# A change to a kernel

A Trainium2 kernel in raw Bass. Each change is traced through the code before it is run; then its result is given, and at the end why.

## The inputs

From the reference program:

~~~python
kernel_name = 'mk_decoder_preln_d1_seqx_r4_0c82c5'
~~~

The reference program's inputs, by name, type and shape:

~~~text
x: float32 [16, 128, 256]
ctx_1024: float32 [16, 128, 256]
mask_1x1xSxS2_bk0: bool [1, 1, 128, 128]
L0_attn_W_Q: float32 [16, 64, 256]
L0_attn_b_Q: float32 [16, 64]
L0_attn_W_K: float32 [16, 64, 256]
L0_attn_b_K: float32 [16, 64]
L0_attn_W_V: float32 [16, 64, 256]
L0_attn_b_V: float32 [16, 64]
L0_attn_W_O: float32 [16, 256, 64]
L0_attn_b_O: float32 [256]
L0_xattn_Wq: float32 [256, 256]
L0_xattn_bq: float32 [256]
L0_xattn_Wk: float32 [256, 256]
L0_xattn_bk: float32 [256]
L0_xattn_Wv: float32 [256, 256]
L0_xattn_bv: float32 [256]
L0_xattn_Wo: float32 [256, 256]
L0_xattn_bo: float32 [256]
L0_ffn_gate_w: float32 [8, 256]
L0_ffn_gate_b: float32 [8]
L0_ffn_rms_w: float32 [8]
L0_ffn_w1: float32 [8, 256, 512]
L0_ffn_b1: float32 [8, 512]
L0_ffn_w2: float32 [8, 512, 256]
L0_ffn_b2: float32 [8, 256]
~~~

## The kernel

This version passes the check below. Parts that the changes do not touch are left out, as marked.

~~~python
from collections import namedtuple
from contextlib import ExitStack
import concourse.bass as bass
# ... lines 4 to 9 stand in the diff
AX = mybir.AxisListType
P = 128
D = 256
KD = D // P
GROUPS = 4
TILES = 4
GT = TILES * P
QUADS = 16
PERIOD = QUADS
# ... lines 19 to 21 left out
EXPERTS, HID = 8, 512
MCH = EXPERTS * HID // P
EARLY = 9
PIECE = 512
# ... lines 26 to 30 left out
BQ2, BV2, B1 = 24, 26, 28
BK2 = B1 + MCH
NBIAS = BK2 + 2
Count = namedtuple("Count", "credit per")
def nth(count, ph, g, i):
    return count.credit + GROUPS * sum(count.per[:ph]) + g * count.per[ph] + i + 1
# ... lines 37 to 39 left out
SPLIT = Count(0, (8, 2, 0))
SPLIT_F2 = Count(2, (8, 2, 0))
# ... lines 42 to 48 left out
OPROJ = Count(2, (8, 2, 0))
# ... lines 50 to 52 left out
MSTEP = Count(0, (0, 0, MCH))
MSTEP_F2 = Count(2, (0, 0, MCH))
MSTEP_F4 = Count(4, (0, 0, MCH))
# ... lines 56 to 68 left out
def ring(ph, g, n):
    return (QUADS * (GROUPS * ph + g) + n) % RING
def build(nc, x, ctxT, mask, pieces, gateT, biases, rows, out):
    with ExitStack() as ctx:
        def sb(name, shape, dt):
            return ctx.enter_context(nc.sbuf_tensor(name, shape, dt))
        def bank(name):
            return ctx.enter_context(nc.psum_tensor(name, [P, 512], F32))
        def sem(name):
            return ctx.enter_context(nc.semaphore(name))
        arena = sb("arena", [P, MCH * 2 * PIECE], F32R)
# ... lines 80 to 94 left out
        AT = region(2048).rearrange("p (r s c) -> p r s c", r=2, s=2)
        assert work == MCH * 2 * PIECE
        KS = arena[0:96, 4096:12288].rearrange("p (r u h t) -> p r u h t", r=2, u=4, h=2)
        QS = arena[0:96, 12288:16384].rearrange("p (r u t) -> p r u t", r=2, u=4)
        PT = sb("PT", [P, 2, 2, 512], F32R)
        XT = sb("XT", [P, 2, KD, GT], F32R)
        qkv = sb("qkv", [P, 4096], F32)
        V = qkv[:, 0:2048].rearrange("p (r t h c) -> p r t h c", r=2, t=TILES, h=4)
        LT = qkv[0:2 * EXPERTS, 0:GT]
        K = qkv[:, 2048:3072].rearrange("p (r c) -> p r c", r=2)
        Q = qkv[:, 3072:4096].rearrange("p (r c) -> p r c", r=2)
        gate = sb("gate", [P, KD, 2, EXPERTS], F32R)
        probs = sb("probs", [P, RING, 512], F32)
        xs = sb("xs", [P, GROUPS * TILES, D], F32)
        xn = sb("xn", [P, TILES, D], F32)
        craw = sb("craw", [P, KD * GT], F32)
        yo = craw[:, :].rearrange("p (t d) -> p t d", t=TILES)
        wst = sb("wst", [P, 4, PIECE], F32)
        V2 = wst[:, :, :].rearrange("p t (u c) -> p t u c", u=8)
        ident = sb("ident", [P, P], F32)
        bias = sb("bias", [P, NBIAS], F32)
        rowc = sb("rowc", [P, 2 * D + 2 * EXPERTS], F32)
# ... lines 117 to 124 stand in the diff
        rinv = sb("rinv", [P, 4, 4], F32)
        st = sb("st", [P, TILES, 6], F32)
        mv = sb("mv", [P, TILES, 2], F32)
        ve = sb("ve", [P, TILES], F32)
        rstd = sb("rstd", [P, TILES], F32)
        shift = sb("shift", [P, TILES], F32)
        lg = sb("lg", [P, 5, TILES * EXPERTS], F32)
        gs = sb("gs", [P, 8, TILES], F32)
        oraw = sb("oraw", [P, 2, 512], F32)
        opart = sb("opart", [P, 512], F32)
        early = (craw[:, 0:PIECE], craw[:, PIECE:2 * PIECE], opart[:, :])
        b2raw = sb("b2raw", [EXPERTS, D], F32)
        b2half = sb("b2half", [EXPERTS, 2, D], F32R)
        ones = sb("ones", [P, P], F32R)
        stage = nc.dram_tensor("stage", (2, 2, P, GT), F32, kind="Internal").ap()
        A0, A1, S0, S1, T, O, Y0, Y1 = (bank(n) for n in ("A0", "A1", "S0", "S1", "T", "O", "Y0", "Y1"))
        S, Y = (S0, S1), (Y0, Y1)
        H = (A0, A1, S0, S1)
# ... lines 143 to 153 left out
        out_dma = sem("out_dma")
        ready = sem("ready")
        ready_v = sem("ready_v")
# ... lines 157 to 173 left out
        o_hi = sem("o_hi")
        o_lo = sem("o_lo")
        v_zero = sem("v_zero")
        oproj = sem("oproj")
# ... lines 178 to 190 left out
        y_read = sem("y_read")
# ... lines 192 to 204 left out
        lt_copy = sem("lt_copy")
        lg_ps = sem("lg_ps")
        lg_v = sem("lg_v")
        lg_a = sem("lg_a")
# ... lines 209 to 215 stand in the diff
        kq_in = [sem("kq_in0"), sem("kq_in1")]
        kq_first = sem("kq_first")
        k_first = [sem("k_first_hi"), sem("k_first_lo")]
        sp_gate = sem("sp_gate")
# ... lines 220 to 236 left out
        XT1 = ((3, 4), (2, 3))
        ALL = tuple(range(TILES))
        STATS1 = ({0: ALL}, {-6: ALL[:2], -5: ALL[2:]})
        STATS_PARTED = {-8: ALL[:2], -7: ALL[2:]}
# ... lines 241 to 247 stand in the diff
        HALF_AT = {0: 0, 4: 1}
        CROSS = ((0, 1), (0, 0), (1, 0), (1, 1))
        def opening(g):
            return isinstance(g, int) and g == 0
# ... lines 252 to 259 left out
        def steps(name, ph, g, v, lag=0):
            v -= lag
            ahead = ph == 2 or ph == 1 and g > 0
            if name == "exp":
# ... lines 264 to 269 left out
                return [(q,)] if 0 <= q < QUADS else []
            if name in ("quad", "cross", "even", "odd"):
# ... lines 272 to 274 left out
                return [(q,)] if wanted and 0 <= q < QUADS else []
            if name in ("qk", "v"):
# ... lines 277 to 283 left out
                if name == "qk" and isinstance(g, int) and g == 1 and v in KEYS_SECOND:
# ... lines 285 to 293 left out
            if name == "proj":
                q = v - SCORES[ph]
                if ph == 0:
                    return [(q // 2, (2 * (q % 2), 2 * (q % 2) + 1))] if 0 <= q < QUADS else []
                late = not (isinstance(g, int) and g == GROUPS - 1)
                return {9: [(0, (0, 1))], 10: [(0, (2, 3))], 16 + late: [(1, (0, 1))],
                        17 + late: [(1, (2, 3))]}.get(q, [])
            if name == "bias":
                at = BIAS_AT[0 if ph == 0 else 1 if g < GROUPS - 1 else 2]
                return [(at.index(v + lag),)] if v + lag in at else []
            if name == "residual":
                at = QUADS - 1 if ph == 0 else RESIDUAL1[g == GROUPS - 1]
# ... lines 306 to 318 left out
                return [] if v not in tiles else [()] if name == "aggr" else [(tiles[v],)]
# ... lines 320 to 324 left out
            if name == "aggr":
                second = ph == 1 and isinstance(g, int) and g == 1
# ... lines 327 to 343 left out
        def run(order, does, ph, g, earlier, slots=PERIOD, later=()):
            skip = SKIP if ph == 1 and opening(g) else 0
            for n in range(skip, slots):
# ... lines 347 to 353 left out
                for name, what, lags in order[kind if kind < len(order) else 0]:
                    for p, gg, v in [(*e, n - skip + (i + 1) * PERIOD) for i, e in reversed([*enumerate(earlier)])] \
                            + [(ph, g, n)] + [(*e, n - PERIOD + (SKIP if e == (1, 0) else 0)) for e in later]:
                        if p < 2 or name in ("stats", "aggr", "norm", "xt0", "xt1"):
# ... lines 358 to 376 left out
        LEAD = len(FIRST_EXPERTS)
        UP_AHEAD = {5: (0,), 8: (1,), 11: (2,), 12: (3,), 14: (4,), 16: (5,)}
        GELU_AHEAD = (0, 1)
        LOW_AHEAD = (0, 1)
        def last_part(ph, g):
            return ph == 2 or ph == 1 and g == GROUPS - 1
        def hid(m):
            return probs[:, ring(1, GROUPS - 1, QUADS - RING + m % 4), :]
        def raw_expert(m):
            return early[m % 3] if m < EARLY else wst[:, m % 4, :]
        def v2(job):
            return V2[:, 2 * job:2 * job + 2, :, :].rearrange(
                "p t u (h c) -> p (t u) h c", h=4)[:, :, 0:4:3, :]
        def bank1(g, i):
            return (A0, A1)[(i + (g == 0)) % 2]
        def v2_raw(g, job):
# ... lines 393 to 416 left out
        def acc_v(g, job):
            if opening(g) and job == 1:
                return O[:, 0:D]
            return A1[:, D:2 * D] if opening(g) and job == 3 else A1[:, 0:D]
# ... lines 421 to 450 left out
        DVE_ORDER = (
            (("inverse", "odd", (0, 0)), ("probs", "odd", (1, 0)), ("xp", "xp_out", (0, 0)),
             ("qk", "q_out", (0, 0)), ("max", "even", (0, 0)), ("out", "odd", (1, 0)),
             ("inverse", "even", (0, 0)), ("out_low", "odd", (1, 0)), ("residual", "residual", (3, 6)),
             ("stats", "stats", (0, 0)), ("aggr", "aggr", (0, 0)), ("norm", "norm", (0, 0))),
            (("probs", "cross", (0, 4)), ("inverse", "cross", (0, 2)), ("out", "cross", (0, 5)),
             ("max", "cross", (0, 0)), ("xt1", "xt1_out", (0, 0)),
             ("qk", "q_out", (0, 0)), ("xt0", "xt0_out", (0, 0)), ("stats", "stats", (0, 0)),
             ("aggr", "aggr", (0, 0)), ("norm", "norm", (0, -1)), ("residual", "residual", (3, 6))),
            (("xt1", "xt1_out", (0, 0)), ("qk", "q_out", (0, 0)),
             ("stats", "stats", (0, 0)), ("aggr", "aggr", (0, 0)), ("norm", "norm", (0, 0)),
             ("xt0", "xt0_out", (0, 0))),
            (("inverse", "cross", (0, 2)), ("out", "cross", (0, 5)), ("probs", "cross", (0, 4)),
             ("max", "cross", (0, 0)), ("qk", "q_out", (0, 0)),
             ("residual", "residual", (3, 6)), ("stats", "stats", (0, 0)), ("aggr", "aggr", (0, 0)),
             ("norm", "norm", (0, -1))),
            (("probs", "odd", (1, 0)), ("out", "odd", (1, 0)), ("out_low", "odd", (1, 0)),
             ("max", "cross", (0, 0)), ("stats", "stats", (0, 0))),
            (("max", "even", (0, 0)), ("qk", "q_out", (0, 0)), ("inverse", "even", (0, 0))),
            (("probs", "odd", (1, 0)), ("max", "even", (0, 0)), ("out", "odd", (1, 0)),
             ("inverse", "even", (0, 0)), ("out_low", "odd", (1, 0)), ("stats", "stats", (0, 0))),
# ... lines 472 to 478 stand in the diff
             ("ctx", "ctx", (0, 0))),
            (("aggr", "aggr", (0, 0)),),
            (("normalise", "quad", (1, 2)), ("out_hi", "cross", (0, 5)), ("out_low", "cross", (0, 6)),
             ("bias", "bias", (3, 6)), ("ctx", "ctx", (0, 0)), ("aggr", "aggr", (0, 0))),
# ... lines 483 to 488 left out
        def _(sp):
            def tokens(g):
                sp.dma_start(xs[:, TILES * g:TILES * (g + 1), :], x[g]).then_inc(x_in, 16)
            def context(g):
                sp.dma_start(craw[:, :].rearrange("p (k t) -> p k t", k=KD),
                             ctxT[g]).then_inc(c_in, 16)
            for t in range(2):
                sp.dma_start(xs[:, t:t + 1, :], x[0][:, t:t + 1, :]).then_inc(x_tile[t], 16)
            for i in range(4):
                sp.dma_start(wst[:, i, :], pieces[w_piece(i)]).then_inc(w_in[i], 16)
            for j in range(4, N1 + N2):
                weight_ready(sp, j - 4)
                sp.dma_start(wst[:, j % 4, :], pieces[w_piece(j)]).then_inc(w_in[j % 4], 16)
                if 6 <= j < 5 + GROUPS:
                    tokens(j - 5)
                if j == 10:
                    context(0)
            def first_experts():
                sp.wait_ge(c_lo, nth(CTX, 1, GROUPS - 1, 0))
                for m in range(3):
                    sp.dma_start(raw_expert(m), pieces[N1 + N2 + m]).then_inc(w_in[m], 16)
            def experts(g):
                for j in range(4):
                    m = 4 * g + j
                    if isinstance(g, int) and m < 3:
                        continue
                    if isinstance(g, int) and m == EARLY:
                        sp.wait_ge(pv_ps, nth(SLOT_F2, 1, GROUPS - 1, QUADS - 1))
                    if not isinstance(g, int) or m >= EARLY:
                        sp.wait_ge(e_split, m - 3)
                    elif m >= 3:
                        sp.wait_ge(e_split, m - 2)
                    sp.dma_start(raw_expert(m) if isinstance(g, int) else wst[:, j, :],
                                 pieces[N1 + N2 + m]).then_inc(w_in[j], 16)
            def stack_free(g, r):
                if opening(g):
                    if r:
                        sp.wait_ge(oproj, nth(OPROJ, 0, GROUPS - 1, CHUNKS1 - 1))
                    else:
                        sp.wait_ge(k_zero, 2)
                        sp.wait_ge(qk_ps, nth(QK, 0, GROUPS - 1, 15))
                else:
                    sp.wait_ge(scores_ps, nth(SLOT, 1, g, 8 * r + 7 - QUADS))
            def stage_keys(g, r):
                sp.wait_ge(qk_lo, nth(QK_F1, 1, g, CROSS.index((r, 1))))
                if g > 0:
                    sp.wait_ge(*((kq_in[1], KQ_IN[1] * g) if r else (kq_first, KQ_FIRST * g)))
                for s in range(2):
                    sp.dma_start(stage[r, s], KP[:, r, s, :].bitcast(F32)).then_inc(k_staged[r], 16)
            def stack_keys(g, r):
                if g == 0 and r == 1:
                    sp.wait_ge(k_zero, 4)
                else:
                    stack_free(g, r)
                sp.wait_ge(k_staged[r], keys_staged(r, g + 1))
                for i, s in enumerate((0, 1, 0)):
                    for h in range(2):
                        sp.dma_start(KS[32 * i + 16 * h:32 * i + 16 * h + 16, r, :, h, :].bitcast(F32),
                                     stage[r, s].rearrange("(u h d) t -> h d u t", h=2, d=DH2)[h]
                                     ).then_inc(kq_in[1] if r else kq_first, 16)
            def queries(g, r, us, i, s):
                sp.wait_ge((qk_hi, qk_lo)[s], nth((QK_HI, QK_F1)[s], 1, g, CROSS.index((r, 0))))
                for u in us:
                    sp.dma_start(QS[32 * i:32 * i + 32, r, u, :].bitcast(F32),
# ... lines 553 to 558 left out
            def first_keys(s):
                sp.wait_ge((qk_hi, qk_lo)[s], nth((QK_HI, QK_F1)[s], 1, 0, 0))
                sp.dma_start(stage[0, s], KP[:, 0, s, :].bitcast(F32)).then_inc(k_first[s], 16)
            def first_stack(i, s):
                sp.wait_ge(k_first[s], 16)
                for h in range(2):
                    sp.dma_start(KS[32 * i + 16 * h:32 * i + 16 * h + 16, 0, :, h, :].bitcast(F32),
                                 stage[0, s].rearrange("(u h d) t -> h d u t", h=2, d=DH2)[h]
                                 ).then_inc(kq_first, 16)
            for g in range(GROUPS):
                if g + 1 < GROUPS:
                    sp.wait_ge(c_lo, nth(CTX, 1, g, 0))
# ... lines 571 to 593 left out
                    stage_keys(g, 1)
                    stack_queries(g, 1, PAIRS, ((2, 1),))
                    stack_keys(g, 1)
            for g in range(4):
                experts(g)
# ... lines 599 to 608 stand in the diff
                for i, (a, b) in enumerate(((0, 0), (0, 1), (1, 0))):
                    mm = pe.matmul(acc, lhs[a], rhs[b], start=first and i == 0,
                                   stop=last and i == 2, skip_group_check=shared)
                return mm
            def tokens_done(ph, g, k):
# ... lines 614 to 617 left out
            def bank_free(g, i):
                if g > 0 and i == 0:
                    pe.wait_ge(v_lo, nth(VJ_F1, 1, g - 1, g == 1))
                elif g == 0 and i == 0:
                    pe.wait_ge(v_lo, nth(VJ_F1, 0, GROUPS - 1, 15))
                    pe.wait_ge(xp_lo, xpe(1, g, 3))
                elif g == 0 and i == 1:
                    pe.wait_ge(qk_lo, nth(QK_F1, 0, GROUPS - 1, 15))
                elif g > 0 and i < 3:
# ... lines 627 to 629 left out
            def project_qk(ph, g, job, halves):
# ... lines 631 to 650 left out
                for k in halves:
                    if ph == 0 and opening(g) and job == 0:
                        tokens_done(ph, g, k)
                    mm = three(bank[:, :], [piece(i, s, k, col, col + P) for s in (0, 1)],
                               [src[:, s, k, :] for s in (0, 1)], k == 0, k == KD - 1)
                if 1 in halves:
                    mm.then_inc(qk_ps, 1)
            def project_v(ph, g, job, halves):
                if ph == 0:
                    if opening(g) and job == 2:
                        pe.wait_ge(v_lo, nth(VJ_F1, ph, g, 0))
                    elif not (opening(g) and job < 4):
# ... lines 663 to 669 left out
                else:
# ... lines 671 to 674 left out
                    tiles = [(2 * job + h, bank1(g, 4 + job)[:, h * D:(h + 1) * D]) for h in halves]
                weight_ready(pe, w_order(i) - 1)
                for t, acc in tiles:
                    for k in range(KD):
                        mm = three(acc,
                                   [src[:, s, k, t * P:(t + 1) * P] for s in (0, 1)],
                                   [piece(i, s, k, 0, D) for s in (0, 1)],
                                   k == 0, k == KD - 1)
                if 1 in halves:
                    mm.then_inc(v_ps, 1)
            def scores(ph, g, n):
# ... lines 686 to 689 left out
                    pe.wait_ge(kq_first, KQ_FIRST * (g + 1))
                elif n in (4, 8):
                    pe.wait_ge(kq_in[n // 8], KQ_IN[n // 8] * (g + 1))
                if n == 0 and opening(g):
# ... lines 694 to 700 stand in the diff
                    b = n % 4
                    acc, at = S[n % 2][:, 256 * j:256 * (j + 1)], slice(b * P, (b + 1) * P)
                    r, u = n // 8, n % 8 // 4 * 2 + j
                    mm = pe.matmul(acc.rearrange("p (h c) -> p h c", h=2), QS[:, r, u, at],
                                   KS[:, r, u, :, at], start=False, stop=True, skip_group_check=True)
                mm.then_inc(scores_ps, 1)
            def chunk_scores(g, c):
                pe.wait_ge(qk_lo, nth(QK_F1, 0, g, 2 * c + 1))
                pe.wait_ge(exped, nth(SLOT_F2, 0, g, 2 * c - 1))
                for b in range(TILES):
                    at = slice(b * P, (b + 1) * P)
                    for h in range(2):
                        rows_ = slice(h * DH1, (h + 1) * DH1)
                        mm = pe.matmul(S[h][:, at], Q[rows_, c % 2, at], K[rows_, c % 2, at],
                                       start=True, stop=True)
                        if b == TILES - 1:
                            mm.then_inc(scores_ps, 1)
            def transpose_probs(ph, g, n):
                pe.wait_ge(normed, nth(SLOT, ph, g, n))
                pe.wait_ge(pt_lo, nth(SLOT_F1, ph, g, n - 1))
                for u in range(4):
                    mm = pe.transpose(T[:, u * P:(u + 1) * P], probs[:, ring(ph, g, n), u * P:(u + 1) * P],
                                      ident[:, :])
                mm.then_inc(pt_ps, 1)
            def probs_v(ph, g, n):
                if n % 2 == 0:
                    return
                pe.wait_ge(pt_lo, nth(SLOT_F1, ph, g, n))
# ... lines 729 to 735 stand in the diff
                if n in (1, 3):
                    pe.wait_ge(v_lo, nth(VJ_F1, ph, g, n // 2))
                for m in (n - 1, n):
                    r, i, b = m // 8, m % 8 // 4, m % 4
                    for u in range(4):
                        mm = pe.matmul(O[32 * u:32 * u + 32, b * P:(b + 1) * P],
# ... lines 742 to 744 left out
                    mm.then_inc(pv_ps, 1)
            def chunk_v(g, c):
                if c % 2 == 0:
                    pe.wait_ge(v_lo, nth(VJ_F1, 0, g, 2 * c + 3))
                pe.wait_ge(o_lo, nth(SPLIT_F2, 0, g, c - 1))
                for b in range(TILES):
                    for h in range(2):
                        mm = pe.matmul(O[h * DH1:(h + 1) * DH1, b * P:(b + 1) * P],
# ... lines 753 to 755 left out
                        if b == TILES - 1:
                            mm.then_inc(pv_ps, 1)
            def project_out(ph, g, c, tiles):
                chunks = CHUNKS1 if ph == 0 else 2
                pe.wait_ge(o_lo, nth(SPLIT_F2, ph, g, c))
                i, k = (4 * (c // 2) + 3, c % 2) if ph == 0 else (N1 + 3, c)
                if c == 0:
                    if ph == 0 and opening(g):
                        pe.wait_ge(b2_sum, 1)
                    pe.wait_ge(y_read, nth(GRP_F1, ph, g, -1))
                weight_ready(pe, w_order(i) - 1)
                for t in tiles:
                    mm = three(Y[t // 2][:, (t % 2) * D:(t % 2 + 1) * D],
                               [AT[:, c % 2, s, t * P:(t + 1) * P] for s in (0, 1)],
                               [piece(i, s, k, 0, D) for s in (0, 1)],
                               c == 0 and t % 2 == 0, c == chunks - 1, True)
                if tiles[-1] == TILES - 1:
                    mm.then_inc(oproj, 1)
            def transpose_tokens(ph, g, banks, free, halves=range(KD)):
# ... lines 775 to 777 left out
                for k in halves:
                    if free[k]:
                        pe.wait_ge(*free[k])
                    for t in range(TILES):
# ... lines 782 to 786 left out
                        mm = pe.transpose(banks[k][:, t * P:(t + 1) * P], xn[:, t, k * P:(k + 1) * P],
                                          ident[:, :])
                    mm.then_inc(xt_ps, 1)
            def transpose_part(ph, g, i):
# ... lines 791 to 793 left out
                for j in range(2):
                    t, k = i // 2 * 2 + j, i % 2
                    mm = pe.transpose(A1[:, D + j * P:D + (j + 1) * P], xn[:, t, k * P:(k + 1) * P],
                                      ident[:, :])
                mm.then_inc(xp_ps, 1)
            def transpose_group(ph, g, k):
                if ph == 0 and opening(g):
                    free = (None, None)
                elif ph == 1 and g > 0:
# ... lines 803 to 810 left out
            def sum_b2(ph, g, n):
                if ph == 0 and opening(g) and n == 8:
                    pe.wait_ge(b2_split, 2)
                    for i in range(2):
                        mm = pe.matmul(Y0[:, 0:D], ones[0:EXPERTS, :], b2half[:, i, :], start=i == 0, stop=i == 1)
                    mm.then_inc(b2_ps, 1)
# ... lines 817 to 819 left out
            def up(g, m):
# ... lines 821 to 824 left out
                for k in range(KD):
                    mm = three(H[m % 4][:, :], [arena[:, m * 2 * PIECE + s * PIECE + k * P:
                                                      m * 2 * PIECE + s * PIECE + (k + 1) * P]
                                                for s in (0, 1)],
                               [XT[:, s, k, :] for s in (0, 1)], k == 0, k == KD - 1)
                mm.then_inc(f1_ps, 1)
            def down(g, m):
                pe.wait_ge(h_lo, nth(MSTEP_F4, 2, g, m))
                if m == 0:
                    pe.wait_ge(y_read, nth(GRP_F1, 2, g, -1))
                for t in range(TILES):
                    mm = three(Y[t // 2][:, (t % 2) * D:(t % 2 + 1) * D],
# ... lines 837 to 844 stand in the diff
                for i, (k, s) in enumerate(((0, 0), (0, 1), (1, 0), (1, 1))):
                    mm = pe.matmul(T[0:2 * EXPERTS, :], gate[:, k, :, :].rearrange("p s e -> p (s e)"),
                                   XT[:, s, k, :], start=i == 0, stop=i == 3)
                mm.then_inc(lt_ps, 1)
            def logits_back(g):
                pe.wait_ge(lt_copy, g + 1)
                pe.sem_inc(pe_gate, 1)
                for t in range(TILES):
                    mm = pe.transpose(T[:, t * 2 * EXPERTS:(t + 1) * 2 * EXPERTS], LT[:, t * P:(t + 1) * P],
                                      ident[0:2 * EXPERTS, 0:2 * EXPERTS])
                mm.then_inc(lg_ps, 1)
            def between_slots(ph, g, n):
                sum_b2(ph, g, n)
                if ph == 2:
                    if n == 16:
                        pe.wait_ge(pt_lo, nth(SLOT_F1, 1, GROUPS - 1, QUADS - 1))
# ... lines 861 to 863 left out
                    for m in UP_AHEAD.get(n, ()):
                        if m in (2, 3):
                            pe.wait_ge(exped, nth(SLOT_F2, 1, GROUPS - 1, QUADS - 4 + m))
# ... lines 867 to 874 left out
            def experts(g):
                first = isinstance(g, int) and g == 0
                last = isinstance(g, int) and g == GROUPS - 1
                lag = 4 if first else 2
                for m in range(6 if first else 0, MCH + lag):
                    if m == MCH - 1 and not last:
                        transpose_tokens(2, g + 1, (T, O), ((lg_v, g * LGV + 1), None))
                    if m < MCH:
# ... lines 883 to 897 left out
        def _(act):
            for t in range(2, TILES):
                act.dma_start(xs[:, t:t + 1, :], x[0][:, t:t + 1, :]).then_inc(x_tile[t], 16)
            act.dma_start(bias[:, :], biases).then_inc(b_in, 16)
            act.dma_start(rowc[:, :], rows[0:1, 0:2 * D + 2 * EXPERTS].to_broadcast(
                [P, 2 * D + 2 * EXPERTS])).then_inc(b_in, 16)
# ... lines 904 to 912 left out
            def part_hi(ph, g, i):
# ... lines 914 to 919 left out
                act.activation(tokens_t(ph, g)[:, 0, k, cols], A1[:, D:2 * D], ACT.Copy).then_inc(xp_hi, 1)
# ... lines 921 to 926 left out
            def qk_evac(ph, g, job):
                if ph == 0:
# ... lines 929 to 932 left out
                    act.activation(K[:, c % 2, :], bank_qk(ph, g, job)[:, :], ACT.Identity,
                                   bias=bias[:, BK1 + c:BK1 + c + 1]).then_inc(qk_lo, 1)
# ... lines 935 to 948 left out
                act.activation((KP if is_k else QP)[:, c, 0, :], bank[:, :], ACT.Identity,
                               bias=bias[:, col:col + 1]).then_inc(qk_hi, 1)
            def v_evac(ph, g, job):
# ... lines 952 to 958 left out
                else:
                    if g == 0:
                        act.wait_ge(v_zero, 1)
                    else:
                        act.wait_ge(pv_ps, nth(SLOT_F2, ph, g - 1, QUADS - 3 + 2 * job))
# ... lines 964 to 966 left out
            def normalise(ph, g, tiles):
# ... lines 968 to 974 left out
                for t in tiles:
                    last = act.activation(xn[:, t, :], xs[:, g * TILES + t, :], ACT.Identity,
                                          bias=shift[:, t:t + 1], scale=rstd[:, t:t + 1])
                if tiles[-1] == TILES - 1:
                    last.then_inc(ln_x, 1)
            def exp_probs(ph, g, n):
# ... lines 981 to 983 left out
                for u in range(4):
                    last = act.activation(probs[:, ring(ph, g, n), u * P:(u + 1) * P],
                                          S[n % 2][:, u * P:(u + 1) * P], ACT.Exp,
                                          bias=nm[:, n % 4, u:u + 1], accum_out=rsum[:, n % 4, u:u + 1])
                last.then_inc(exped, 1)
# ... lines 989 to 991 left out
            def bias_sum(ph, g):
                act.wait_ge(b2_ps, 1)
                act.activation(b2sum[:, :], Y0[:, 0:D], ACT.Copy).then_inc(b2_sum, 1)
# ... lines 995 to 998 left out
            def hidden(g, m):
                act.wait_ge(f1_ps, nth(MSTEP, 2, g, m))
                act.wait_ge(h_lo, nth(MSTEP_F4, 2, g, m - 4))
                if isinstance(g, int) and g == 0 and m < 4:
                    act.wait_ge(pv_ps, nth(SLOT_F2, 1, GROUPS - 1, QUADS - RING + m))
                act.activation(hid(m), H[m % 4][:, :], ACT.Gelu,
                               bias=bias[:, B1 + m:B1 + m + 1]).then_inc(act_done, 1)
# ... lines 1006 to 1008 left out
            def weights(ph, g, n):
# ... lines 1010 to 1014 left out
                if last_part(ph, g) and (ph, n) in FIRST_EXPERTS:
                    m = FIRST_EXPERTS.index((ph, n))
                    if m == 4:
                        act.wait_ge(scores_ps, nth(SLOT, 1, GROUPS - 1, QUADS - 1))
# ... lines 1019 to 1028 left out
            def experts(g):
                last = isinstance(g, int) and g == GROUPS - 1
# ... lines 1031 to 1050 left out
        def _(dve):
            def sub_lo(out_, src, hi, sem_):
                dve.tensor_tensor(out_, src, hi.bitcast(F32), ALU.subtract).then_inc(sem_, 1)
# ... lines 1054 to 1058 left out
            def ln_finish(ph, g):
                dve.wait_ge(ln_stat, nth(LNST, ph, g, TILES - 1))
                dve.sem_inc(dve_gate, 1)
                for t in range(TILES):
                    last = dve.bn_aggr(mv[:, t, :], st[:, t, :])
                last.then_inc(ln_aggr, 1)
                dve.wait_ge(ln_aggr, nth(GRP, ph, g, 0))
                dve.tensor_scalar(ve[:, :], mv[:, :, 1], LN_EPS, None, ALU.add).then_inc(ln_var, 1)
            def ln_apply(ph, g, tiles):
                if tiles[0] == 0:
                    dve.wait_ge(ln_rstd, nth(GRP, ph, g, 0))
                if shifted(ph, g):
                    if tiles[0] == 0:
                        dve.scalar_tensor_tensor(shift[:, :], mv[:, :, 0], -1.0, rstd[:, :], ALU.mult,
                                                 ALU.mult).then_inc(ln_shift, 1)
# ... lines 1074 to 1076 left out
                elif not (ph == 0 and g == 0):
                    dve.wait_ge(xt_ps, xte(0, 0, KD - 1) if ph == 0 else xte(ph, g, -1))
                for t in tiles:
                    tile_ = g * TILES + t
                    src = xs[:, tile_, :] if isinstance(tile_, int) else \
                        xs[:, bass.ds(tile_, 1), :].rearrange("p a d -> p (a d)")
                    last = dve.tensor_scalar(xn[:, t, :], src, mv[:, t, 0:1], rstd[:, t:t + 1],
                                             ALU.subtract, ALU.mult)
                    if ph == 0 and opening(g) and t < TILES - 1:
                        last.then_inc(ln_tile, 1)
                if tiles[-1] == TILES - 1:
                    last.then_inc(ln_x, 1)
            def tokens_lo(ph, g, banks, halves=range(KD)):
                for k in halves:
                    dve.wait_ge(xt_hi, xte(ph, g, k))
                    to = tokens_t(ph, g)
                    last = dve.tensor_tensor(to[:, 1, k, :], banks[k][:, :], to[:, 0, k, :].bitcast(F32),
                                             ALU.subtract)
                    last.then_inc(xt_lo, 1)
            def part_lo(ph, g, i):
                cols, k, to = slice(i // 2 * D, i // 2 * D + D), i % 2, tokens_t(ph, g)
                dve.wait_ge(xp_hi, xpe(ph, g, i))
                dve.wait_ge(v_lo, nth(VJ_F1, 0, g - 1 if ph == 0 else GROUPS - 1, 11 + i))
                sub_lo(to[:, 1, k, cols], A1[:, D:2 * D], to[:, 0, k, cols], xp_lo)
            def weight_lo(i):
# ... lines 1102 to 1104 left out
                dve.scalar_tensor_tensor(arena[:, at + PIECE:at + 2 * PIECE],
                                         wst[:, (w_order(i) - 1) % 4, :], scale,
                                         arena[:, at:at + PIECE].bitcast(F32), ALU.mult,
                                         ALU.subtract).then_inc(w_split, 1)
            def qk_low(ph, g, job):
                if ph == 0:
# ... lines 1111 to 1114 left out
                    dve.tensor_scalar(Q[:, c % 2, :], bank_qk(ph, g, job)[:, :], bias[:, BQ1 + c:BQ1 + c + 1],
                                      None, ALU.add).then_inc(qk_lo, 1)
                    return
                (c, is_k), bank = CROSS[job], bank1(g, job)
                dve.wait_ge(qk_hi, nth(QK_HI, ph, g, job))
                to, col = KP if is_k else QP, (BK2 if is_k else BQ2) + c
                dve.scalar_tensor_tensor(to[:, c, 1, :], bank[:, :], bias[:, col:col + 1],
                                         to[:, c, 0, :].bitcast(F32), ALU.add, ALU.subtract).then_inc(qk_lo, 1)
            def constants():
# ... lines 1124 to 1130 stand in the diff
                    dve.wait_ge(scores_ps, nth(SLOT, ph, g, n))
                    s3 = S[n % 2][:, :].rearrange("p (u c) -> p u c", u=4)
                    dve.tensor_reduce(nm[:, n % 4, :], s3, axis=AX.X, op=ALU.max, negate=True
                                      ).then_inc(maxed, 1)
            def row_inverse(ph, g, n):
# ... lines 1136 to 1139 left out
                dve.tensor_copy(probs[:, ring(ph, g, n), :], T[:, :]).then_inc(pt_lo, 1)
            def out_sum(ph, g, n):
                if ph == 0:
                    c = n // 2
                    dve.wait_ge(pv_ps, nth(SLOT_F2, ph, g, n))
# ... lines 1145 to 1158 stand in the diff
                    dve.wait_ge(pv_ps, nth(SLOT_F2, ph, g, n))
                    dve.wait_ge(o_lo, nth(SPLIT_F2, ph, g, r - 2))
                    dve.tensor_scalar(oraw[:, r, :], O[:, :], bias[:, BV2 + r:BV2 + r + 1],
                                      None, ALU.add).then_inc(o_sum, 1)
            def out_low(ph, g, n):
                c = n // 2
                dve.wait_ge(o_hi, nth(SPLIT, ph, g, c))
                dve.scalar_tensor_tensor(AT[:, c % 2, 1, :], O[:, :], bias[:, BV1 + c:BV1 + c + 1],
                                         AT[:, c % 2, 0, :].bitcast(F32), ALU.add, ALU.subtract
                                         ).then_inc(o_lo, 1)
            def add_residual(ph, g, halves):
                dve.wait_ge(oproj, nth(OPROJ, ph, g, OPROJ.per[ph] - 1))
                dve.wait_ge(x_biased, nth(GRP, ph, g, 0))
                for j in halves:
                    at = g * TILES + 2 * j
                    dst = xs[:, bass.ds(at, 2), :] if not isinstance(at, int) else xs[:, at:at + 2, :]
                    last = dve.tensor_tensor(dst, Y[j][:, :].rearrange("p (t d) -> p t d", t=2), dst,
                                             ALU.add)
                if 1 in halves:
                    last.then_inc(y_read, 1)
            def stats(ph, g, tiles):
# ... lines 1180 to 1182 left out
                elif ph > 0:
                    if ph == 1:
                        dve.wait_ge(y_read, nth(GRP_F1, 0, g, 0))
                    else:
                        dve.wait_ge(y_read, nth(GRP_F1, 1, g, 0))
                    dve.sem_inc(dve_gate, 1)
# ... lines 1189 to 1221 left out
            def gating(g, step):
# ... lines 1223 to 1226 left out
                def row(i):
                    return rowc[:, 2 * D + i * EXPERTS:2 * D + (i + 1) * EXPERTS].unsqueeze(1) \
                        .to_broadcast([P, TILES, EXPERTS])
                def col(i):
                    return gs[:, i, :].unsqueeze(2).to_broadcast([P, TILES, EXPERTS])
                if step == 0:
                    dve.wait_ge(lg_ps, g + 1)
                    t4 = T[:, 0:TILES * 2 * EXPERTS].rearrange("p (t s e) -> p t s e", t=TILES, s=2)
                    dve.tensor_tensor(l3(4), t4[:, :, 0, :], row(0), ALU.add).then_inc(lg_a, 1)
                    dve.wait_ge(lg_a, g + 1)
                    dve.tensor_tensor(l3(0), t4[:, :, 1, :], l3(4), ALU.add).then_inc(lg_v, 1)
                elif step == 1:
                    after(1)
                    dve.tensor_tensor(lg[:, 1, :], lg[:, 0, :], lg[:, 0, :], ALU.mult).then_inc(lg_v, 1)
                elif step == 2:
                    after(2)
                    dve.tensor_reduce(gs[:, 0, :], l3(1), axis=AX.X, op=ALU.add).then_inc(lg_v, 1)
                elif step == 3:
                    after(3)
                    dve.tensor_scalar(gs[:, 1, :], gs[:, 0, :], 1.0 / EXPERTS, F32_EPS, ALU.mult,
                                      ALU.add).then_inc(lg_v, 1)
                elif step == 4:
                    dve.wait_ge(lg_pow, g + 1)
                    dve.tensor_tensor(l3(1), l3(0), col(2), ALU.mult).then_inc(lg_v, 1)
                elif step == 5:
                    after(5)
                    dve.tensor_tensor(l3(2), l3(1), row(1), ALU.mult).then_inc(lg_v, 1)
                elif step == 6:
                    after(6)
                    dve.tensor_reduce(gs[:, 3, :], l3(2), axis=AX.X, op=ALU.max).then_inc(lg_v, 1)
                elif step == 7:
                    after(7)
                    dve.tensor_tensor(l3(3), l3(2), col(3), ALU.subtract).then_inc(lg_v, 1)
                elif step == 8:
                    dve.wait_ge(lg_exp, g + 1)
                    dve.tensor_reduce(gs[:, 4, :], l3(4), axis=AX.X, op=ALU.add).then_inc(lg_v, 1)
                elif step == 9:
                    after(9)
                    dve.reciprocal(gs[:, 5, :], gs[:, 4, :]).then_inc(lg_v, 1)
                elif step == 10:
                    after(10)
                    dve.tensor_scalar(gs[:, 6, :], gs[:, 5, :], 1e-6, None, ALU.add).then_inc(lg_v, 1)
                elif step == 11:
                    after(11)
                    dve.reciprocal(gs[:, 3, :], gs[:, 6, :]).then_inc(lg_v, 1)
                elif step == 12:
                    after(12)
                    dve.tensor_tensor(gs[:, 7, :], gs[:, 5, :], gs[:, 3, :], ALU.mult).then_inc(ng_done, 1)
            def tokens(g, t):
                at = g * TILES + t
                return xs[:, at, :] if isinstance(at, int) else \
                    xs[:, bass.ds(at, 1), :].rearrange("p a d -> p (a d)")
            def gate_bias(g, t):
                if t == 0:
                    dve.wait_ge(ng_done, g + 1)
                    if isinstance(g, int) and g == 0:
                        dve.wait_ge(b2_sum, 1)
                last = dve.scalar_tensor_tensor(tokens(g, t), b2sum[:, :], gs[:, 7, t:t + 1], tokens(g, t),
                                                ALU.mult, ALU.add)
                if t == TILES - 1:
# ... lines 1287 to 1304 stand in the diff
                for m in range(MCH):
                    if not (isinstance(g, int) and g == 0 and m in LOW_AHEAD):
                        hidden_lo(g, m)
                    if isinstance(g, int) and g == 0 and m + LEAD < MCH:
                        if m == 0:
                            dve.wait_ge(e_split, LEAD)
# ... lines 1311 to 1315 left out
                    if m >= MCH - TILES:
                        gate_bias(g, m - MCH + TILES)
                    if not last:
                        if 20 <= m < 24:
                            if m == 20:
                                dve.wait_ge(y_read, nth(GRP_F1, 1, g + 1, 0))
                                dve.sem_inc(dve_gate, 1)
# ... lines 1323 to 1327 left out
                if not last:
                    tokens_lo(2, g + 1, (T, O))
# ... lines 1330 to 1335 left out
        def _(pool):
            for s, c in ((pt_ps, 4), (exped, 2), (pv_ps, 2), (pt_lo, 1), (o_sum, 1), (o_lo, 2), (oproj, 2),
                         (qk_lo, 1), (v_lo, 1), (y_read, 1), (act_done, 4), (h_lo, 4), (f2_ps, 2)):
                pool.sem_inc(s, c)
            pool.memset(ones[:, :].bitcast(F32), 1.0).then_inc(warm, 1)
            pool.memset(ident[:, :], 0.0).then_inc(ready, 1)
            pool.wait_ge(ready, 1)
            pool.affine_select(out=ident[:, :], in_=ident[:, :], compare_op=ALU.not_equal, fill=1.0,
                               base=0, pattern=[[-1, P]], channel_multiplier=1).then_inc(ready, 1)
            def split_b2():
# ... lines 1346 to 1348 left out
                pool.tensor_tensor(b2half[:, 1, :], b2raw[:, :], b2half[:, 0, :].bitcast(F32),
                                   ALU.subtract).then_inc(b2_split, 1)
            def weight_low(i):
# ... lines 1352 to 1354 left out
                pool.tensor_tensor(arena[:, at + PIECE:at + 2 * PIECE], raw,
                                   arena[:, at:at + PIECE].bitcast(F32), ALU.subtract).then_inc(w_low, 1)
            def inv_sqrt(ph, g):
                if ph == 0 and isinstance(g, int) and g == 0:
                    pool.wait_ge(ready_v, 1)
                pool.wait_ge(ln_var, nth(GRP, ph, g, 0))
                pool.tensor_tensor(rstd[:, :], ve[:, :], mhalf[:, :], ALU.pow).then_inc(ln_rstd, 1)
            def normalise(ph, g, n):
                pool.wait_ge(inverted, nth(SLOT, ph, g, n))
                p3 = probs[:, ring(ph, g, n), :].rearrange("p (u c) -> p u c", u=4)
# ... lines 1365 to 1378 stand in the diff
                                       ALU.subtract).then_inc(o_lo, 1)
            def out_bias(ph, g, part):
                if part == 0:
                    pool.wait_ge(ln_x, nth(GRP, ph, g, 0))
                    pool.sem_inc(pool_gate, 1)
                at = g * TILES + 2 * part
                dst = xs[:, at:at + 2, :] if isinstance(at, int) else xs[:, bass.ds(at, 2), :]
                add = pool.tensor_tensor(dst, dst, rowc[:, ph * D:(ph + 1) * D].unsqueeze(1)
                                         .to_broadcast([P, 2, D]), ALU.add)
                if part == 1:
                    add.then_inc(x_biased, 1)
            def split_context(ph, g, to, part):
# ... lines 1391 to 1405 left out
                rest = pool.tensor_tensor(lo, raw, hi.bitcast(F32), ALU.subtract)
                if part == 3:
                    rest.then_inc(c_lo, 1)
            def blank_keys(half):
                if half == 0:
                    pool.wait_ge(oproj, nth(OPROJ, 0, GROUPS - 1, 5))
                at = 8192 + 2048 * half
                pool.memset(arena[:, at:at + 2048].bitcast(F32), 0.0).then_inc(k_zero, 1)
            def expert_low(m):
                at = m * 2 * PIECE
                pool.wait_ge(e_hi, m + 1)
                pool.tensor_tensor(arena[:, at + PIECE:at + 2 * PIECE], raw_expert(m),
                                   arena[:, at:at + PIECE].bitcast(F32), ALU.subtract).then_inc(e_split, 1)
            def once(ph, g, n):
# ... lines 1420 to 1427 left out
                if ph == 1 and opening(g) and n - SKIP in (2, 3):
                    pool.wait_ge(oproj, nth(OPROJ, 0, GROUPS - 1, 3))
# ... lines 1430 to 1441 left out
                if (ph, n) == (0, 1) and opening(g):
                    pool.wait_ge(b_in, 64)
                    for at, w, dh in ((BQ1, 8, DH1), (BQ2, 2, DH2)):
                        pool.tensor_scalar(bias[:, at:at + w], bias[:, at:at + w], dh ** -0.5, None,
                                           ALU.mult).then_inc(ready_b, 1)
# ... lines 1447 to 1449 left out
            def inv_rms(g):
                pool.wait_ge(lg_v, g * LGV + 4)
                pool.tensor_tensor(gs[:, 2, :], gs[:, 1, :], mhalf[:, :], ALU.pow).then_inc(lg_pow, 1)
# ... lines 1453 to 1501 left out
~~~

## The check

Each version is built for the chip and then run in the instruction-level simulator with its race detector on. The run must end, and the outputs must be finite and agree with the reference within bounds. A version can fail by a data race, a semaphore race, a deadlock, NaN or inf, wrong values, a read of memory that it has not written, or a refusal by the build. The simulator fills memory that was never written with NaN and refuses most reads of bytes that still belong to an earlier tile. The race detector takes semaphore waits and drains, with what follows from them, as order. Queue order serves between TensorE's matmuls and transposes, except in the row-tile case below; on another engine it does not order a compute instruction's write after an earlier compute instruction's read, whatever the distance. It also counts as data races, when nothing orders them, two engines on one PSUM bank and 32-partition quadrant, reads included; two matmuls from different row tiles of one tiling mode into one bank and quadrant; and two Pool instructions in which different Q7 cores both read or both write the same 16 partitions, the cores being counted from each operand's start partition. A wait on an engine's compute instruction covers its earlier compute instructions. Most reads of SBUF or PSUM bytes last written under another tensor's name are refused, padding included.

## Change 1, to the kernel above

~~~diff
--- before.py
+++ after.py
@@ -4,6 +4,7 @@
 from concourse import mybir
 F32 = mybir.dt.float32
 F32R = mybir.dt.float32r
+BF16 = mybir.dt.bfloat16
 U8 = mybir.dt.uint8
 ALU = mybir.AluOpType
 ACT = mybir.ActivationFunctionType
@@ -117,8 +118,8 @@
         b2sum = sb("b2sum", [P, D], F32)
         gst = sb("gst", [P, KD * EXPERTS], F32)
         msk = sb("msk", [P, P], U8)
-        dropped = sb("dropped", [P, P], F32R)
-        identr = sb("identr", [P, P], F32R)
+        dropped = sb("dropped", [P, P], BF16)
+        ident16 = sb("ident16", [P, P], BF16)
         mhalf = sb("mhalf", [P, TILES], F32)
         nm = sb("nm", [P, 4, 4], F32)
         rsum = sb("rsum", [P, 4, 4], F32)
@@ -209,7 +210,7 @@
         lg_pow = sem("lg_pow")
         lg_exp = sem("lg_exp")
         fin = sem("fin")
-        y_half = sem("y_half")
+        y_tile = sem("y_tile")
         x_gated = sem("x_gated")
         k_zero = sem("k_zero")
         k_staged = [sem("k_staged0"), sem("k_staged1")]
@@ -241,7 +242,7 @@
         AGGR_PARTED = -6
         AGGR1 = (0, -4)
         NORM1 = ({1: ALL}, {-1: ALL[:2], 1: ALL[2:]})
-        NORM_PARTED = {-5: ALL[:2], -4: ALL[2:]}
+        NORM_PARTED = {-4: ALL[:2], -3: ALL[2:]}
         PARTS_AT = -1
         BIAS_AT = ((14, 17), (19, 21), (13, 14))
         RESIDUAL1 = (QUADS + 4, QUADS + 1)
@@ -472,7 +473,7 @@
             (("inverse", "odd", (0, 0)), ("qk", "q_out", (0, 0)), ("stats", "stats", (0, 0))))
         POOL_ORDER = (
             (("normalise", "quad", (1, 2)), ("out_hi", "cross", (0, 5)), ("out_low", "cross", (0, 6)),
-             ("bias", "bias", (3, 6)), ("aggr", "aggr", (0, 0)),
+             ("bias", "bias", (3, 6)), ("aggr", "aggr", (1, 1)),
              ("ctx", "ctx", (0, 0))),
             (("normalise", "quad", (1, 2)), ("out_hi", "cross", (0, 5)), ("out_low", "cross", (0, 6)),
              ("bias", "bias", (3, 6)), ("aggr", "aggr", (0, 0)),
@@ -599,10 +600,10 @@
             with sp.Fori(4, MCH // 4) as g:
                 experts(g)
             for g in range(GROUPS):
-                for j in range(2):
-                    sp.wait_ge(fin, 2 * g + j + 1)
-                    sp.dma_start(out[g][:, 2 * j:2 * j + 2, :], yo[:, 2 * j:2 * j + 2, :]).then_inc(out_dma, 16)
-            sp.wait_ge(out_dma, GROUPS * 32)
+                for j, (a, b) in enumerate(((0, 2), (2, 3), (3, 4))):
+                    sp.wait_ge(fin, 3 * g + j + 1)
+                    sp.dma_start(out[g][:, a:b, :], yo[:, a:b, :]).then_inc(out_dma, 16)
+            sp.wait_ge(out_dma, GROUPS * 48)
         @block.tensor
         def _(pe):
             def three(acc, lhs, rhs, first=True, last=True, shared=False):
@@ -694,7 +695,7 @@
                     pe.wait_ge(ready_v, 2)
                 pe.wait_ge(exped, nth(SLOT_F2, ph, g, n - 2))
                 pe.sem_inc(pe_gate, 1)
-                pe.matmul(S[n % 2][:, :].rearrange("p (u c) -> p u c", u=4), identr[:, :],
+                pe.matmul(S[n % 2][:, :].rearrange("p (u c) -> p u c", u=4), ident16[:, :],
                           dropped[:, :].unsqueeze(1).to_broadcast([P, 4, P]),
                           start=True, stop=True, skip_group_check=True)
                 for j in range(2):
@@ -729,7 +730,9 @@
                 if ph == 0:
                     chunk_v(g, n // 2)
                     return
-                if n % 8 == 1:
+                if n == 9 and g == GROUPS - 1:
+                    pe.wait_ge(o_lo, nth(SPLIT_F2, ph, g, 0))
+                elif n % 8 == 1:
                     pe.wait_ge(o_sum, nth(OUT_F1, ph, g, n // 8 - 1))
                 if g == 0 and n == 1:
                     pe.wait_ge(o_lo, nth(SPLIT_F2, 0, GROUPS - 1, CHUNKS1 - 1))
@@ -837,8 +840,8 @@
                                [PT[:, m % 2, s, t * P:(t + 1) * P] for s in (0, 1)],
                                [piece(m, s, 1, 0, D) for s in (0, 1)],
                                m == 0 and t % 2 == 0, m == MCH - 1, True)
-                    if m == MCH - 1 and t == 1:
-                        mm.then_inc(y_half, 1)
+                    if m == MCH - 1 and t < TILES - 1:
+                        mm.then_inc(y_tile, 1)
                 mm.then_inc(f2_ps, 1)
             def logits(g):
                 pe.wait_ge(xt_lo, xte(2, g, KD - 1))
@@ -1124,7 +1127,7 @@
                 dve.wait_ge(b_in, 64)
                 dve.wait_ge(ready, 2)
                 dve.tensor_scalar(dropped[:, :], msk[:, :], 0.0, MASKED, ALU.is_equal, ALU.mult)
-                dve.tensor_copy(identr[:, :], ident[:, :]).then_inc(ready_v, 1)
+                dve.tensor_copy(ident16[:, :], ident[:, :]).then_inc(ready_v, 1)
             dve.memset(mhalf[:, :], -0.5).then_inc(ready_v, 1)
             def row_max(ph, g, quad):
                 for n in (quad, quad + 1) if ph == 0 else (quad,):
@@ -1145,14 +1148,15 @@
                     dve.wait_ge(oproj, nth(OPROJ, ph, g, c - 2))
                     dve.tensor_scalar(AT[:, c % 2, 0, :], O[:, :], bias[:, BV1 + c:BV1 + c + 1],
                                       None, ALU.add).then_inc(o_hi, 1)
-                elif g == GROUPS - 1 and n == QUADS - 1:
+                elif g == GROUPS - 1 and n % 8 == 7:
+                    r = n // 8
                     dve.wait_ge(pv_ps, nth(SLOT_F2, ph, g, n))
-                    dve.wait_ge(oproj, nth(OPROJ, ph, g, -1))
-                    dve.tensor_scalar(AT[:, 1, 0, :], O[:, :], bias[:, BV2 + 1:BV2 + 2], None,
+                    dve.wait_ge(oproj, nth(OPROJ, ph, g, r - 2))
+                    dve.tensor_scalar(AT[:, r, 0, :], O[:, :], bias[:, BV2 + r:BV2 + r + 1], None,
                                       ALU.add).then_inc(o_hi, 1)
-                    dve.wait_ge(o_hi, nth(SPLIT, ph, g, 1))
-                    dve.scalar_tensor_tensor(AT[:, 1, 1, :], O[:, :], bias[:, BV2 + 1:BV2 + 2],
-                                             AT[:, 1, 0, :].bitcast(F32), ALU.add, ALU.subtract
+                    dve.wait_ge(o_hi, nth(SPLIT, ph, g, r))
+                    dve.scalar_tensor_tensor(AT[:, r, 1, :], O[:, :], bias[:, BV2 + r:BV2 + r + 1],
+                                             AT[:, r, 0, :].bitcast(F32), ALU.add, ALU.subtract
                                              ).then_inc(o_lo, 1)
                 elif n % 8 == 7:
                     r = n // 8
@@ -1287,18 +1291,18 @@
                     last.then_inc(x_gated, 1)
             def finish(g):
                 dve.wait_ge(x_gated, g + 1)
-                for j in range(2):
-                    if j == 0:
-                        dve.wait_ge(y_half, g + 1)
+                if not (isinstance(g, int) and g == 0):
+                    dve.wait_ge(out_dma, g * 48)
+                for t in range(TILES):
+                    if t < TILES - 1:
+                        dve.wait_ge(y_tile, g * (TILES - 1) + t + 1)
                     else:
                         dve.wait_ge(f2_ps, nth(MSTEP_F2, 2, g, MCH - 1))
-                    if not (isinstance(g, int) and g == 0):
-                        dve.wait_ge(out_dma, g * 32)
-                    for t in (2 * j, 2 * j + 1):
-                        last = dve.scalar_tensor_tensor(yo[:, t, :], Y[j][:, (t % 2) * D:(t % 2 + 1) * D],
-                                                        gs[:, 7, t:t + 1], tokens(g, t), ALU.mult, ALU.add)
-                    last.then_inc(fin, 1)
-                dve.wait_ge(fin, 2 * g + 2)
+                    done = dve.scalar_tensor_tensor(yo[:, t, :], Y[t // 2][:, (t % 2) * D:(t % 2 + 1) * D],
+                                                    gs[:, 7, t:t + 1], tokens(g, t), ALU.mult, ALU.add)
+                    if t > 0:
+                        done.then_inc(fin, 1)
+                dve.wait_ge(fin, 3 * g + 3)
                 dve.sem_inc(y_read, 1)
             def experts(g):
                 last = isinstance(g, int) and g == GROUPS - 1
@@ -1365,14 +1369,14 @@
                 pool.tensor_tensor(p3, p3, rinv[:, n % 4, :].unsqueeze(2).to_broadcast([P, 4, P]),
                                    ALU.mult).then_inc(normed, 1)
             def out_hi(ph, g, n):
-                if n % 8 == 7 and (g, n) != (GROUPS - 1, QUADS - 1):
+                if n % 8 == 7 and g < GROUPS - 1:
                     r = n // 8
                     pool.wait_ge(o_sum, nth(OUT_F1, ph, g, r))
                     pool.wait_ge(oproj, nth(OPROJ, ph, g, r - 2))
                     pool.sem_inc(pool_gate, 1)
                     pool.tensor_copy(AT[:, r, 0, :], oraw[:, r, :]).then_inc(o_hi, 1)
             def out_low(ph, g, n):
-                if n % 8 == 7 and (g, n) != (GROUPS - 1, QUADS - 1):
+                if n % 8 == 7 and g < GROUPS - 1:
                     r = n // 8
                     pool.wait_ge(o_hi, nth(SPLIT, ph, g, r))
                     pool.tensor_tensor(AT[:, r, 1, :], oraw[:, r, :], AT[:, r, 0, :].bitcast(F32),
~~~

### Trace

1. Hunks in order.
- `BF16` is added; `dropped` becomes bf16, `identr` becomes `ident16` bf16 [128,128].
- Semaphore `y_half` is renamed `y_tile`.
- `NORM_PARTED` slots move from -5/-4 to -4/-3.
- POOL_ORDER kind 0: `aggr` lags (0,0) become (1,1) (`inv_sqrt`, `rstd`, `ln_rstd`).
- SP output: three DMAs per group (tiles 0:2, 2:3, 3:4), `fin` 3 per group, `out_dma` 48 per group.
- `scores`: the mask matmul uses `ident16` and `dropped` into S0/S1.
- `probs_v`: at n=9, g=3 the wait is on `o_lo` instead of `o_sum` (bank O).
- `down`: `y_tile` rises after tiles 0, 1, 2 of the last m (banks Y0, Y1).
- `constants`: copy into `ident16`.
- `out_sum`: for g=3 VectorE splits O into AT for both r=0 and r=1.
- `finish`: per-tile waits and reads of Y0/Y1, writes `yo`, `fin` counts.
- Pool `out_hi`/`out_low`: skipped for all of g=3.

2. bf16 operands. `dropped` is written by `tensor_scalar` from `msk`, `ident16` by `tensor_copy` from `ident`; both go to SBUF, each under its own name. The copy increments `ready_v`, which covers the earlier `dropped` write, and PE has `pe.wait_ge(ready_v, 2)` at the opening slot. Both matmul operands are bf16 and the output is fp32 PSUM, a legal pairing. 0 and 1 are exact in bf16. The value of `MASKED` is left out; rounding a mask constant to bf16 changes it by under half a percent. SBUF use shrinks by 512 bytes per partition.

3. `NORM_PARTED` and Pool's `aggr` lag. Pool's `inv_sqrt` is issued one slot later, and VectorE's parted `norm` also one slot later, with `AGGR_PARTED = -6` unchanged. `ln_apply` still waits `ln_rstd` at `nth(GRP, ph, g, 0)` and `inv_sqrt` still waits `ln_var`, so the data order of `ve`, `rstd` and `xn` is kept. Could the later position close a cycle, for the `NORM1` entry at slot 1 or the transposes from `PARTS_AT = -1`? The bodies of `steps` and `run` that place these are left out, so this is not decided here.

4. Output counts on SP and VectorE. `finish` increments `fin` for t=1,2,3: three per group. For g=0, SP waits `fin` 1, 2, 3 and sends tiles 0:2, 2:3, 3:4. `fin`=1 comes from the t=1 instruction, which covers t=0. For g=3 the waits are 10, 11, 12. `out_dma` gains 3×16=48 per group; `dve.wait_ge(out_dma, g * 48)` is 48, 96, 144, and the last wait is 192. Can DMAs of group g fill the count for group g-1? They need `fin` ≥ 3g+1, which follows the VectorE wait, so the full count means all earlier stores from `yo` have landed. `dve.wait_ge(fin, 3 * g + 3)` then precedes `y_read`, which guards the next group's `down` at m=0.

5. Bank O at g=3 in phase 1. `SPLIT = Count(0,(8,2,0))` and `SPLIT_F2` has credit 2. `nth(SPLIT_F2,1,3,0)` = 2+32+6+0+1 = 41. `o_lo` stands at 2+32+6 = 40 after group 2, so 41 is the r=0 low half of group 3, now the VectorE `scalar_tensor_tensor` that last reads O. PE's n=9 matmuls into O wait on it, which closes that write-after-read. Could `o_lo` reach 41 otherwise? The 40th increment comes from Pool's `out_low(1,2,15)`. VectorE's `dve.wait_ge(oproj, nth(OPROJ,1,3,-2))` = 2+32+6-2+1 = 39 is chunk 0 of group 2's projection, which waited `o_lo` 39 only. Chunk 1 of group 2 is 40.

6. The ordering of increments 40 and 41 on `o_lo`, and 38 and 39 on `o_hi`. In the old code, Pool's own queue ordered group 3's r=0 behind group 2's r=1. Now increment 40 is Pool's and 41 is VectorE's. VectorE also waits `pv_ps` for slot 7 of group 3. By `steps("proj")`, chunk 1 of group 2 is issued at q=17 and 18, early in group 3's period, and it waits `o_lo` ≥ 40. PE's `probs_v(1,3,7)` would follow it in the queue if the lags put it later; `SCORES` and the PE order are left out. Counted from `SCORES`, with Pool lag 6 for `out_low` at n=15, group 2's slot falls at 21, which is slot 5 of group 3, while VectorE's `out` for n=7 with lag 5 falls at slot 12. The order through PE is plausible, but the printed lines do not prove it.

7. `o_sum` for g=3. It is no longer incremented at r=0. Its printed waiters are `probs_v` for `n % 8 == 1`, where n=9 of g=3 is rerouted and n=1 waits for group 2's r=1, and Pool's `out_hi`, now skipped for g=3. No printed wait is left short.

8. `y_tile` against the matmuls of the last m. In `down(g, 31)` the accumulators are: t=0 `Y0[:,0:256]`, t=1 `Y0[:,256:512]`, t=2 `Y1[:,0:256]`, t=3 `Y1[:,256:512]`. Each is [128,256] fp32, so Y0 and Y1 are each one 2 KiB bank holding two tiles on all four quadrants. `y_tile` rises after the third matmul of t=0, t=1 and t=2: values 1, 2, 3 for g=0, and 10, 11, 12 for g=3. No PE wait is printed between the tiles of the `for t` loop, so the three t=1 matmuls follow t=0's directly.

9. VectorE's reads in `finish(0)`. At t=0 it waits `x_gated` ≥ 1 and `y_tile` ≥ 1, then reads `Y[0][:, 0:256]`. `y_tile`=1 orders the read after t=0's matmuls only. Does any other wait order it after t=1's matmuls into `Y0[:,256:512]`? `x_gated` comes from VectorE's `gate_bias`, which touches no Y bank. `hidden_lo(g,31)` precedes `down(g,31)` through `h_lo`, so it cannot wait on that call's `f2_ps`. PE's t=1 matmuls do not wait on the VectorE read either. The old `y_half` rose after t=1, when Y0 was complete; that guard is gone. The Trainium skill, PSUM — Partial Sum Buffer, states that a TensorE write and a VectorE read on one bank and quadrant collide even at disjoint columns, and that guards go by bank and quadrant. The check counts this pair as a data race.

10. The remaining tiles. t=1 waits `y_tile` ≥ 2, after all Y0 writes, and is ordered. t=2 waits `y_tile` ≥ 3 and reads `Y1[:,0:256]` while t=3's matmuls write `Y1[:,256:512]` with no order: the same fault on Y1. t=3 waits `f2_ps` for m=31 and is ordered.

11. Weighing. The unordered read of Y0 in `finish(0)` against the t=1 matmuls holds on every schedule, since no semaphore links them. The possible cycle of step 3 and the possible `o_lo`/`o_hi` ambiguity of step 6 would come earlier in the run, but they rest on lines left out and rank lower. The forecast is a data race, a PSUM bank conflict on Y0 at the end of the first expert group.

Verdict before the run: it fails with a data race (chance of passing: 4 in 100).

### Result

The version failed with a data race.

~~~text
PsumBankConflict: PSUM bank conflict (core 0): DVE READ(Y0) and the earlier PE WRITE(Y0) both use PSUM bank 6, partitions 0-31, and nothing orders them: the earlier instruction is PE instruction #3597 and engine DVE is only synchronized with PE instructions through #3594.
Prior Instruction I-5360 :  PE Matmult out=[dt.float32@Y0_set+256:[[512, 128], [1, 256]]] in=[dt.float32r@arena_set+32000:[[32768, 128], [1, 256]], dt.float32r@PT_set+1664:[[2048, 128], [1, 128]]] start_tensor_calc=False stop_tensor_calc=True tile_size=(128, 128) tile_position=(0, 0)  update:S[y_tile]++1
Current Instruction I-10353 : DVE TensorScalarPtr wait:S[y_tile]>=1 out=[dt.float32@craw_set:[[1024, 128], [1, 256]]] in=[dt.float32@Y0_set:[[512, 128], [1, 256]], dt.float32@gs_set+28:[[32, 128], [1, 1]], dt.float32@xs_set:[[4096, 128], [1, 256]]] op0=AluOpType.mult reverse0=False op1=AluOpType.add reverse1=False apply_transpose=False is_tensor_scalar_addr=False is_scalar_tensor_tensor=True is_tensor_tensor_scan=False negate_second_output=False 
~~~

## Trying a fix

Step 9 found this fault. DVE I-10353, released by `y_tile` ≥ 1, is ordered only through PE #3594, t=0's last matmul; #3597 is t=1's last, at Y0+256. Step 10 names Y1's twin. Each bank's first read must wait for both its tiles.

~~~diff
--- before.py
+++ after.py
@@ -841,5 +841,5 @@
                                [piece(m, s, 1, 0, D) for s in (0, 1)],
                                m == 0 and t % 2 == 0, m == MCH - 1, True)
-                    if m == MCH - 1 and t < TILES - 1:
+                    if m == MCH - 1 and t == 1:
                         mm.then_inc(y_tile, 1)
                 mm.then_inc(f2_ps, 1)
@@ -1295,7 +1295,7 @@
                     dve.wait_ge(out_dma, g * 48)
                 for t in range(TILES):
-                    if t < TILES - 1:
-                        dve.wait_ge(y_tile, g * (TILES - 1) + t + 1)
-                    else:
+                    if t == 0:
+                        dve.wait_ge(y_tile, g + 1)
+                    elif t == 2:
                         dve.wait_ge(f2_ps, nth(MSTEP_F2, 2, g, MCH - 1))
                     done = dve.scalar_tensor_tensor(yo[:, t, :], Y[t // 2][:, (t % 2) * D:(t % 2 + 1) * D],
~~~

`y_tile` now rises once per group, when Y0 is complete, and the Y1 reads begin after `f2_ps`, when Y1 is complete. The later tile of each bank follows in VectorE's queue. The three stores, `fin` and `out_dma` keep their counts. The run reached `finish(0)`, which makes a deadlock at step 3 or an `o_lo` fault at step 6 unlikely. A fault in later groups, or wrong values from the bf16 mask, remains possible but small. Chance of passing: 87 in 100.

The patched version passed the check.

The run confirms the bank order on both sides: Y0 read after tile 1's matmuls, Y1 after tile 3's. It proves no hunk alone, and the patched version was not run on a chip. The patch cures the fault and adds no order beyond what the shared banks need. It gives up reading tiles 0 and 2 while their neighbours accumulate; the per-tile stores of tiles 2 and 3 stay.

## Why change 1 failed

The deciding rule is in the Trainium skill, PSUM — Partial Sum Buffer: two engines that access one bank and quadrant at the same time collide even at disjoint columns, and the run ends with status 1004 and mostly wrong reads. A chip would be harmed when the two overlap (not run).

The original kernel was protected by `y_half`, raised at `t == 1`, and by `f2_ps` before both Y1 reads.

The trace in hindsight. Steps 8, 9 and 10 decided it, and they hold. The counts recompute: 41, 39 and 40 in step 5, 38 and 39 in step 6, 192 in step 4, and 10 to 12 in step 8.

Steps 3 and 6 rested on left-out lines, as did step 6's slots 5 and 12, step 2's `MASKED` and step 9's remark on `hidden_lo`. The patched version keeps the slot shifts, the bf16 mask and the g=3 split, and it passed. The cycle and the `o_lo`/`o_hi` ambiguity therefore do not trip the check. The Y1 fault of step 10 was never reported, since the run had stopped at Y0; the patch mended it along with the first.

To carry over. When a change signals matmul results to VectorE or ScalarE at a finer grain, map each accumulator slice to its PSUM bank and quadrant. Check that every matmul into that bank and quadrant, not just one into the columns read, is ordered before or after each read.
